# A change to a kernel

A Trainium2 kernel in Tile for eight cores. Each change is traced through the code before it is run; then its result is given, and at the end why.

## The inputs

From the reference program:

~~~python
kernel_name = 'mk_xattn_ffn_d1_seqx_r8_a7a450'
~~~

The reference program's inputs, by name, type and shape, before any split over the cores:

~~~text
x: bfloat16 [16, 128, 256]
ctx_1024: bfloat16 [16, 128, 128]
L0_xattn_Wq: bfloat16 [256, 2048]
L0_xattn_Wk: bfloat16 [128, 2048]
L0_xattn_Wv: bfloat16 [128, 2048]
L0_xattn_Wo: bfloat16 [2048, 256]
L0_xattn_gq: bfloat16 [128]
L0_xattn_gk: bfloat16 [128]
L0_ffn_w_gate: bfloat16 [1024, 256]
L0_ffn_w_up: bfloat16 [1024, 256]
L0_ffn_w_down: bfloat16 [256, 1024]
L0_ffn_ln_weight: bfloat16 [1024]
~~~

## The kernel

This version passes the check below.

~~~python
from contextlib import nullcontext
import concourse.bass as bass
import concourse.tile as tile
from concourse import mybir
from concourse.masks import make_identity
BF = mybir.dt.bfloat16
F32 = mybir.dt.float32
I8 = mybir.dt.int8
ALU = mybir.AluOpType
ACT = mybir.ActivationFunctionType
AX = mybir.AxisListType
ALL = ("core_a", "core_b", "hbm")
GROUPS = [list(range(8))]
MAGIC = 12582912.0
WARM = 0
def input_shard_spec():
    return {
        "x": (ALL, None, None),
        "ctx_1024": (ALL, None, None),
        "L0_xattn_Wv": (None, ALL),
        "L0_xattn_Wo": (ALL, None),
        "L0_ffn_w_gate": (ALL, None),
        "L0_ffn_w_up": (ALL, None),
        "L0_ffn_w_down": (None, ALL),
    }
def bc(ap, n):
    return ap.unsqueeze(2).broadcast_to([ap.shape[0], ap.shape[1], n])
def run(*gens):
    gens = list(gens)
    while gens:
        for gen in list(gens):
            try:
                next(gen)
            except StopIteration:
                gens.remove(gen)
def kernel(tc, ins, outs):
    nc = tc.nc
    v, s, t, g = nc.vector, nc.scalar, nc.tensor, nc.gpsimd
    x, ctx = ins["x"], ins["ctx_1024"]
    Wq, Wk, Wv, Wo = (ins["L0_xattn_" + n] for n in ("Wq", "Wk", "Wv", "Wo"))
    wg, wu, wd, lnw = (ins["L0_ffn_" + n] for n in ("w_gate", "w_up", "w_down", "ln_weight"))
    out = outs[0]
    with tc.sbuf_pool(name="c", bufs=1) as c, tc.sbuf_pool(name="w", bufs=4) as w, \
            tc.psum_pool(name="pp", bufs=6) as pp, tc.psum_pool(name="pt", bufs=1) as pt, \
            tc.psum_pool(name="po", bufs=1) as po:
        x_sb = c.tile([128, 2, 256], BF, name="x_sb")
        ctx_sb = c.tile([128, 2, 128], BF, name="ctx_sb")
        wg_sb = c.tile([128, 256], BF, name="wg_sb")
        wu_sb = c.tile([128, 256], BF, name="wu_sb")
        wd_sb = c.tile([128, 2, 128], BF, name="wd_sb")
        wv_sb = c.tile([128, 256], BF, name="wv_sb")
        wo_sb = c.tile([128, 2, 256], BF, name="wo_sb")
        wk_sb = c.tile([128, 2048], BF, name="wk_sb")
        wq_sb = c.tile([128, 2, 2048], BF, name="wq_sb")
        lnw_sb = c.tile([128, 1024], BF, name="lnw_sb")
        gqk_b = c.tile([128, 2], BF, name="gqk_b")
        wq_v = Wq[:, :].rearrange("(a p) i -> p a i", p=128)
        nc.sync.dma_start(out=x_sb[:], in_=x[:, :, :].rearrange("b p d -> p b d"))
        nc.scalar.dma_start(out=ctx_sb[:], in_=ctx[:, :, :].rearrange("b p d -> p b d"))
        nc.sync.dma_start(out=wk_sb[:, :512], in_=Wk[:, :512])
        nc.scalar.dma_start(out=wq_sb[:, :, 0:512], in_=wq_v[:, :, 0:512])
        nc.sync.dma_start(out=wk_sb[:, 512:], in_=Wk[:, 512:])
        nc.scalar.dma_start(out=wq_sb[:, :, 512:1024], in_=wq_v[:, :, 512:1024])
        s.preload_act_table_set("natural_log_exp_and_others")
        nc.sync.dma_start(out=wg_sb[:], in_=wg[:, :])
        nc.sync.dma_start(out=wu_sb[:], in_=wu[:, :])
        nc.sync.dma_start(out=wd_sb[:], in_=wd[:, :].rearrange("(a p) i -> p a i", p=128))
        nc.sync.dma_start(out=gqk_b[:, 0:1], in_=ins["L0_xattn_gq"][:].unsqueeze(1))
        nc.sync.dma_start(out=gqk_b[:, 1:2], in_=ins["L0_xattn_gk"][:].unsqueeze(1))
        nc.sync.dma_start(out=wq_sb[:, :, 1024:], in_=wq_v[:, :, 1024:])
        nc.sync.dma_start(out=wv_sb[:], in_=Wv[:, :])
        nc.sync.dma_start(out=wo_sb[:], in_=Wo[:, :].rearrange("(a p) i -> p a i", p=128))
        nc.sync.dma_start(out=lnw_sb[:], in_=lnw[:].unsqueeze(0).broadcast_to([128, 1024]))
        warm = c.tile([128, 512], BF, name="warm")
        v.memset(warm[:], 0.0)
        ident = c.tile([128, 128], BF, name="ident")
        make_identity(nc, ident[:])
        ones_b = c.tile([128, 1], BF, name="ones_b")
        v.memset(ones_b[:], 1.0)
        ones_f = c.tile([128, 128], F32, name="ones_f")
        v.memset(ones_f[:], 1.0)
        mhalf = c.tile([128, 1], F32, name="mhalf")
        v.memset(mhalf[:], -0.5)
        half = c.tile([128, 1], F32, name="half")
        v.memset(half[:], 0.5)
        e5 = c.tile([128, 1], F32, name="e5")
        v.memset(e5[:], 1e-5)
        e5d = c.tile([128, 1], F32, name="e5d")
        v.memset(e5d[:], 128e-5)
        magic = c.tile([128, 1], F32, name="magic")
        v.memset(magic[:], MAGIC)
        wsum = c.tile([128, 4], F32, name="wsum")
        v.memset(wsum[:], 0.0)
        wsum_all = c.tile([128, 8, 4], F32, name="wsum_all")
        n_all = c.tile([128, 8, 512], BF, name="n_all")
        w_all = c.tile([128, 8, 768], BF, name="w_all")
        every = [c.tile([128, 8, 256], BF, name=f"every{b}") for b in range(2)]
        wmean = c.tile([128, 4], F32, name="wmean")
        wsc = c.tile([128, 4], F32, name="wsc")
        winv = c.tile([128, 4], F32, name="winv")
        gqk = c.tile([128, 1], F32, name="gqk")
        ctxT = c.tile([128, 2, 128], BF, name="ctxT")
        hT = c.tile([128, 2, 256], BF, name="hT")
        rqk = c.tile([128, 4, 2, 2, 4], F32, name="rqk")
        eT = c.tile([128, 2, 16, 128], BF, name="eT")
        knT = c.tile([128, 2, 16, 128], BF, name="knT")
        qnT = c.tile([128, 2, 16, 128], BF, name="qnT")
        uT = c.tile([128, 2, 16, 128], BF, name="uT")
        x2 = c.tile([128, 2, 256], F32, name="x2")
        fin = c.tile([128, 2, 256], BF, name="fin")
        wps = pp.tile([128, 512], F32, name="u")
        for i in range(8):
            t.matmul(wps[:], lhsT=warm[:, :128], rhs=warm[:], start=True, stop=True)
        with tc.collective(replica_groups=GROUPS, sems=5,
                           shared_outs=[wsum_all[:], n_all[:], w_all[:], every[0][:], every[1][:]]) as cc:
            def gather(i, dst, src):
                cc.remote_dma_broadcast_einops(dst, src, remote_sem=cc.sems[i], repeat="R p f -> S p R f")
            marks = {}
            def head():
                cT_ps = pp.tile([128, 2, 128], BF, name="u")
                for b in range(2):
                    t.transpose(cT_ps[:, b, :], ctx_sb[:, b, :], ident[:])
                v.tensor_copy(out=ctxT[:], in_=cT_ps[:])
                yield
                mv = c.tile([128, 2, 2], F32, name="mv0")
                for b in range(2):
                    st = w.tile([128, 6], F32, name="st")
                    v.bn_stats(out=st[:], in_=x_sb[:, b, :])
                    v.bn_aggr(out=mv[:, b, :], in_=st[:])
                rs = c.tile([128, 2], F32, name="rs0")
                s.activation(out=rs[:], in_=mv[:, :, 1], func=ACT.Ln, bias=e5[:])
                s.activation(out=rs[:], in_=rs[:], func=ACT.Exp, scale=-0.5)
                yield
                for b in range(2):
                    h = w.tile([128, 256], BF, name="h")
                    v.tensor_scalar(out=h[:], in0=x_sb[:, b, :], scalar1=mv[:, b, 0:1], scalar2=rs[:, b:b + 1],
                                    op0=ALU.subtract, op1=ALU.mult)
                    h_ps = pp.tile([128, 2, 128], BF, name="u")
                    for k in range(2):
                        t.transpose(h_ps[:, k, :], h[:, k * 128:(k + 1) * 128], ident[:])
                    last = v.tensor_copy(out=hT[:, :, b * 128:(b + 1) * 128], in_=h_ps[:])
                marks["hT"] = last
                yield
            def weights():
                with tc.issue_after(marks["hT"].ins):
                    v.tensor_reduce(out=wsum[:, 0:1], in_=wg_sb[:], axis=AX.X, op=ALU.add, apply_absolute_value=True)
                    v.tensor_reduce(out=wsum[:, 1:2], in_=wu_sb[:], axis=AX.X, op=ALU.add, apply_absolute_value=True)
                    v.tensor_reduce(out=wsum[:, 2:3], in_=wd_sb[:], axis=AX.XY, op=ALU.add, apply_absolute_value=True)
                    v.scalar_tensor_tensor(out=gqk[:], in0=gqk_b[:, 0:1], scalar=128.0 ** 0.5, in1=gqk_b[:, 1:2], op0=ALU.mult, op1=ALU.mult)
                gather(0, wsum_all[:], wsum[:])
                yield
                wvT_ps = pp.tile([128, 2, 128], BF, name="u")
                for j in range(2):
                    t.transpose(wvT_ps[:, j, :], wv_sb[:, j * 128:(j + 1) * 128], ident[:])
                wvT = c.tile([128, 2, 128], BF, name="wvT")
                v.tensor_copy(out=wvT[:], in_=wvT_ps[:])
                n_ps = pp.tile([128, 2, 256], F32, name="u")
                for j in range(2):
                    t.matmul(n_ps[:, j, :], lhsT=wvT[:, j, :], rhs=wo_sb[:, j, :], start=True, stop=True)
                n_sb = c.tile([128, 512], BF, name="n_sb")
                s.copy(out=n_sb[:], in_=n_ps[:].rearrange("p a b -> p (a b)"))
                gather(1, n_all[:], n_sb[:])
                yield
                yield
                cc.wait_inc(cc.sems[0], 16, acquire=[wsum_all[:]])
                wred = c.tile([128, 4], F32, name="wred")
                v.tensor_reduce(out=wred[:], in_=wsum_all[:].rearrange("p r f -> p f r"), axis=AX.X, op=ALU.add)
                wt_ps = pp.tile([128, 4], F32, name="u")
                t.matmul(wt_ps[:], lhsT=ones_f[:], rhs=wred[:], start=True, stop=True)
                v.tensor_scalar(out=wmean[:], in0=wt_ps[:], scalar1=1.0 / (1024 * 256), scalar2=1e-5, op0=ALU.mult, op1=ALU.max)
                v.reciprocal(out=winv[:], in_=wmean[:])
                g.tensor_scalar(out=wsc[:, 0:2], in0=wmean[:, 0:2], scalar1=1.0 / 127, scalar2=None, op0=ALU.mult)
                g.tensor_scalar(out=wsc[:, 2:4], in0=wmean[:, 1:3], scalar1=1.0 / 127, scalar2=None, op0=ALU.mult)
                g.tensor_scalar(out=wsc[:, 2:3], in0=wsc[:, 2:3], scalar1=1.0 / 32, scalar2=None, op0=ALU.mult)
                yield
                tern = c.tile([128, 3, 256], BF, name="tern")
                for i, src in enumerate((wg_sb[:], wu_sb[:], wd_sb[:].rearrange("p a b -> p (a b)"))):
                    f1 = w.tile([128, 256], F32, name="f1")
                    s.activation(out=f1[:], in_=src, func=ACT.Identity, scale=winv[:, i:i + 1], bias=magic[:])
                    v.tensor_scalar(out=tern[:, i, :], in0=f1[:], scalar1=MAGIC, scalar2=1.0, op0=ALU.subtract, op1=ALU.min)
                yield
                tT_ps = pp.tile([128, 6, 128], BF, name="u")
                for i in range(6):
                    t.transpose(tT_ps[:, i, :], tern[:, i // 2, (i % 2) * 128:(i % 2) * 128 + 128], ident[:])
                ternT = c.tile([128, 768], BF, name="ternT")
                v.tensor_scalar(out=ternT[:], in0=tT_ps[:].rearrange("p a b -> p (a b)"), scalar1=-1.0, scalar2=None, op0=ALU.max)
                gather(2, w_all[:], ternT[:])
                yield
                cc.wait_inc(cc.sems[1], 16, acquire=[n_all[:]])
                cc.wait_inc(cc.sems[2], 16, acquire=[w_all[:]])
            def norms(gr):
                ssp = pt.tile([128, 2, 2, 4], F32, name="t")
                for is_q in (0, 1):
                    for j2 in range(2):
                        kp = pp.tile([128, 2, 256], F32, name="u")
                        for j in range(2):
                            hh = gr * 4 + j2 * 2 + j
                            if is_q:
                                for k in range(2):
                                    t.matmul(kp[:, j, :], lhsT=wq_sb[:, k, hh * 128:(hh + 1) * 128], rhs=hT[:, k, :],
                                             start=k == 0, stop=k == 1)
                            else:
                                t.matmul(kp[:, j, :], lhsT=wk_sb[:, hh * 128:(hh + 1) * 128],
                                         rhs=ctxT[:].rearrange("p b k -> p (b k)"), start=True, stop=True)
                        k2 = w.tile([128, 2, 256], BF, name="k2")
                        s.activation(out=k2[:], in_=kp[:], func=ACT.Square)
                        for j in range(2):
                            for b in range(2):
                                jj = j2 * 2 + j
                                t.matmul(ssp[:, is_q, b, jj:jj + 1], lhsT=k2[:, j, b * 128:(b + 1) * 128],
                                         rhs=ones_b[:], start=True, stop=True)
                    yield
                r = rqk[:, gr, :, :, :].rearrange("p a b j -> p (a b j)")
                s.activation(out=r, in_=ssp[:].rearrange("p a b j -> p (a b j)"), func=ACT.Ln, bias=e5d[:])
                s.activation(out=r, in_=r, func=ACT.Exp, scale=-0.5)
                yield
            kq = {}
            def s1(b, gr):
                cols = slice(gr * 512, (gr + 1) * 512)
                for is_q in (0, 1):
                    kp = pp.tile([128, 4, 128], F32, name="u")
                    if is_q:
                        for k in range(2):
                            t.matmul(kp[:], lhsT=hT[:, k, b * 128:(b + 1) * 128], rhs=wq_sb[:, k, cols], start=k == 0, stop=k == 1)
                    else:
                        t.matmul(kp[:], lhsT=ctxT[:, b, :], rhs=wk_sb[:, cols], start=True, stop=True)
                    kn = w.tile([128, 4, 128], BF, name=f"kn{is_q}")
                    v.tensor_tensor(out=kn[:], in0=kp[:], in1=bc(rqk[:, gr, is_q, b, :], 128), op=ALU.mult)
                    kq[b, gr, is_q] = kn
            def s2(b, gr):
                hs = slice(gr * 4, gr * 4 + 4)
                for is_q in (0, 1):
                    kn = kq[b, gr, is_q]
                    kt = pp.tile([128, 4, 128], BF, name="u")
                    for j in range(4):
                        t.transpose(kt[:, j, :], kn[:, j, :], ident[:])
                    if is_q:
                        s.copy(out=qnT[:, b, hs, :], in_=kt[:])
                    elif b:
                        s.mul(out=knT[:, b, hs, :], in_=kt[:], mul=gqk[:])
                    else:
                        v.tensor_scalar(out=knT[:, b, hs, :], in0=kt[:], scalar1=gqk[:], scalar2=None, op0=ALU.mult)
            def s3(b, gr):
                h0 = gr * 4
                sc = pp.tile([128, 4, 128], F32, name="u")
                for j in range(4):
                    t.matmul(sc[:, j, :], lhsT=qnT[:, b, h0 + j, :], rhs=knT[:, b, h0 + j, :], start=True, stop=True)
                nmx = w.tile([128, 4], BF, name="nmx")
                v.tensor_reduce(out=nmx[:], in_=sc[:], axis=AX.X, op=ALU.max, negate=True)
                kq[b, gr, "m"] = nmx
            def s4(b, gr):
                h0 = gr * 4
                nmx = kq[b, gr, "m"]
                sT = pp.tile([128, 4, 128], F32, name="u")
                for j in range(4):
                    t.matmul(sT[:, j, :], lhsT=knT[:, b, h0 + j, :], rhs=qnT[:, b, h0 + j, :], start=True, stop=False)
                    t.matmul(sT[:, j, :], lhsT=nmx[:, j:j + 1].broadcast_to([128, 128]), rhs=ident[:], start=False, stop=True)
                e = s.activation(out=eT[:, b, h0:h0 + 4, :], in_=sT[:], func=ACT.Exp)
                if (b, gr) == (1, 3):
                    with tc.issue_after(e.ins):
                        s.preload_act_table_set("silu_and_others")
            def s5(b, gr):
                h0 = gr * 4
                up = pp.tile([128, 4, 128], F32, name="u")
                dn = pt.tile([128, 4], F32, name="t")
                for j in range(4):
                    t.matmul(dn[:, j:j + 1], lhsT=eT[:, b, h0 + j, :], rhs=ones_b[:], start=True, stop=True)
                    t.matmul(up[:, j, :], lhsT=eT[:, b, h0 + j, :], rhs=ctx_sb[:, b, :], start=True, stop=True)
                rd = w.tile([128, 4], F32, name="rd")
                v.reciprocal(out=rd[:], in_=dn[:])
                un = w.tile([128, 4, 128], BF, name="un")
                v.tensor_tensor(out=un[:], in0=up[:], in1=bc(rd[:], 128), op=ALU.mult)
                kq[b, gr, "u"] = un
            def s6(b, gr):
                h0 = gr * 4
                un = kq[b, gr, "u"]
                ut = pp.tile([128, 4, 128], BF, name="u")
                for j in range(4):
                    t.transpose(ut[:, j, :], un[:, j, :], ident[:])
                s.copy(out=uT[:, b, h0:h0 + 4, :], in_=ut[:])
            def s7(b, gr):
                if gr == 0:
                    kq[b, "o"] = po.tile([128, 256], F32, name="o")
                op = kq[b, "o"]
                for hh in range(gr * 4, gr * 4 + 4):
                    t.matmul(op[:], lhsT=uT[:, b, hh, :], rhs=n_all[:, hh // 2, (hh % 2) * 256:(hh % 2) * 256 + 256],
                             start=hh == 0, stop=hh == 15)
            def pipe():
                chunks = [(b, gr) for b in range(2) for gr in range(4)]
                stages = [s1, s2, s3, s4, s5, s6, s7]
                for it in range(len(chunks) + len(stages) - 1):
                    for k in range(len(stages) - 1, -1, -1):
                        if 0 <= it - k < len(chunks):
                            stages[k](*chunks[it - k])
                            yield
                    if it < 3:
                        yield from norms(it + 1)
                    yield "it"
            def warm_after(inst, n):
                for _ in range(n):
                    m = t.matmul(kq["warm"][:], lhsT=ident[:], rhs=warm[:], start=True, stop=True)
                    tc.add_manual_dep(m.ins, inst.ins.name, mybir.DependencyInfo(mybir.DependencyClass.Sync, mybir.DependencyReason.DATA),
                                      reason="warm")
            def ffn(b):
                op = kq[b, "o"]
                nw = WARM if b else 0
                if b:
                    kq["warm"] = pt.tile([128, 512], F32, name="t")
                i = v.tensor_tensor(out=x2[:, b, :], in0=op[:], in1=x_sb[:, b, :], op=ALU.add)
                warm_after(i, nw)
                yield
                st = w.tile([128, 6], F32, name="st")
                mv = w.tile([128, 2], F32, name="mv")
                v.bn_stats(out=st[:], in_=x2[:, b, :])
                v.bn_aggr(out=mv[:], in_=st[:])
                rs = w.tile([128, 1], F32, name="rs")
                va = w.tile([128, 1], F32, name="va")
                sd = w.tile([128, 1], F32, name="sd")
                g.tensor_scalar(out=va[:], in0=mv[:, 1:2], scalar1=1e-5, scalar2=None, op0=ALU.add)
                g.tensor_tensor(out=sd[:], in0=va[:], in1=half[:], op=ALU.pow)
                xc = w.tile([128, 256], F32, name="xc")
                i = v.tensor_scalar(out=xc[:], in0=x2[:, b, :], scalar1=mv[:, 0:1], scalar2=None, op0=ALU.subtract)
                warm_after(i, nw)
                am = w.tile([128, 1], F32, name="am")
                v.tensor_reduce(out=am[:], in_=xc[:], axis=AX.X, op=ALU.max, apply_absolute_value=True)
                yield
                v.tensor_scalar(out=am[:], in0=sd[:], scalar1=1e-5, scalar2=am[:], op0=ALU.mult, op1=ALU.max)
                sq = w.tile([128, 1], F32, name="sq")
                v.reciprocal(out=sq[:], in_=am[:])
                f2 = w.tile([128, 256], I8, name="f2")
                xq = w.tile([128, 256], BF, name="xq")
                i = v.tensor_scalar(out=f2[:], in0=xc[:], scalar1=sq[:], scalar2=127.0, op0=ALU.mult, op1=ALU.mult)
                warm_after(i, nw)
                v.tensor_copy(out=xq[:], in_=f2[:])
                xq_ps = pp.tile([128, 2, 128], BF, name="u")
                for k in range(2):
                    t.transpose(xq_ps[:, k, :], xq[:, k * 128:(k + 1) * 128], ident[:])
                xqT = w.tile([128, 2, 128], BF, name="xqT")
                v.tensor_copy(out=xqT[:], in_=xq_ps[:])
                g.tensor_tensor(out=rs[:], in0=va[:], in1=mhalf[:], op=ALU.pow)
                cg = w.tile([128, 4], F32, name="cg")
                g.tensor_scalar(out=cg[:], in0=wsc[:], scalar1=am[:], scalar2=rs[:], op0=ALU.mult, op1=ALU.mult)
                yield
                th = w.tile([128, 1024], F32, name="th")
                p = w.tile([128, 1024], BF, name="p")
                p2 = w.tile([128, 1024], BF, name="p2")
                pw = w.tile([128, 1024], BF, name="pw")
                ss = w.tile([128, 2], F32, name="ssp")
                am2 = w.tile([128, 2], F32, name="am2")
                hv = [slice(0, 512), slice(512, 1024)]
                GU = {}
                for n in range(2):
                    for P, off in (("G", 0), ("U", 256)):
                        ps_ = GU[P, n] = pp.tile([128, 512], F32, name="u")
                        for k in range(2):
                            t.matmul(ps_[:], lhsT=xqT[:, k, :],
                                     rhs=w_all[:, n * 4:n * 4 + 4, off + k * 128:off + k * 128 + 128], start=k == 0, stop=k == 1)
                    s.activation(out=th[:, hv[n]], in_=GU["G", n][:], func=ACT.Silu, scale=cg[:, 0:1])
                    yield
                ce = w.tile([128, 1], F32, name="ce")
                v.reciprocal(out=ce[:], in_=cg[:, 1:2])
                for n in range(2):
                    i = v.tensor_tensor(out=p[:, hv[n]], in0=th[:, hv[n]], in1=GU["U", n][:], op=ALU.mult)
                    warm_after(i, nw)
                    s.activation(out=p2[:, hv[n]], in_=p[:, hv[n]], func=ACT.Square, scale=cg[:, 2:3], accum_out=ss[:, n:n + 1])
                    v.tensor_tensor(out=pw[:, hv[n]], in0=p[:, hv[n]], in1=lnw_sb[:, hv[n]], op=ALU.mult)
                    yield
                for n in range(2):
                    i = v.tensor_reduce(out=am2[:, n:n + 1], in_=pw[:, hv[n]], axis=AX.X, op=ALU.max, apply_absolute_value=True)
                    warm_after(i, nw)
                yield
                ms = w.tile([128, 1], F32, name="ms")
                s2 = w.tile([128, 1], F32, name="s2")
                g.tensor_scalar(out=ms[:], in0=ss[:, 0:1], scalar1=ss[:, 1:2], scalar2=1e-6, op0=ALU.add, op1=ALU.add)
                g.tensor_tensor(out=s2[:], in0=ms[:], in1=half[:], op=ALU.pow)
                g.tensor_scalar(out=s2[:], in0=s2[:], scalar1=ce[:], scalar2=1e-5, op0=ALU.mult, op1=ALU.mult)
                m1 = w.tile([128, 1], F32, name="m1")
                v.scalar_tensor_tensor(out=m1[:], in0=am2[:, 0:1], scalar=am2[:, 1:2], in1=s2[:], op0=ALU.max, op1=ALU.max)
                qs = w.tile([128, 1], F32, name="qs")
                v.reciprocal(out=qs[:], in_=m1[:])
                dq = w.tile([128, 1], F32, name="dq")
                g.tensor_tensor(out=dq[:], in0=ms[:], in1=mhalf[:], op=ALU.pow)
                g.tensor_scalar(out=dq[:], in0=dq[:], scalar1=cg[:, 1:2], scalar2=wsc[:, 3:4], op0=ALU.mult, op1=ALU.mult)
                g.tensor_tensor(out=dq[:], in0=dq[:], in1=m1[:], op=ALU.mult)
                yield
                f3 = w.tile([128, 1024], I8, name="f3")
                hq = w.tile([128, 1024], BF, name="hq")
                hqT = w.tile([128, 8, 128], BF, name="hqT")
                y = pp.tile([128, 256], F32, name="u")
                for n in range(2):
                    i = v.tensor_scalar(out=f3[:, hv[n]], in0=pw[:, hv[n]], scalar1=qs[:], scalar2=127.0, op0=ALU.mult, op1=ALU.mult)
                    warm_after(i, nw)
                    if n:
                        v.tensor_copy(out=hq[:, hv[n]], in_=f3[:, hv[n]])
                    else:
                        s.copy(out=hq[:, hv[n]], in_=f3[:, hv[n]])
                    hq_ps = pp.tile([128, 4, 128], BF, name="u")
                    for i in range(4):
                        t.transpose(hq_ps[:, i, :], hq[:, n * 512 + i * 128:n * 512 + (i + 1) * 128], ident[:])
                    v.tensor_copy(out=hqT[:, n * 4:n * 4 + 4, :], in_=hq_ps[:])
                    yield
                for i in range(8):
                    t.matmul(y[:], lhsT=hqT[:, i, :], rhs=w_all[:, i, 512:768], start=i == 0, stop=i == 7)
                v.scalar_tensor_tensor(out=fin[:, b, :], in0=y[:], scalar=dq[:], in1=x2[:, b, :], op0=ALU.mult, op1=ALU.add)
                gather(3 + b, every[b][:], fin[:, b, :])
                yield
            def store(b):
                cc.wait_inc(cc.sems[3 + b], 16, acquire=[every[b][:]])
                nc.sync.dma_start(out=out[:, :, :].rearrange("(r b) p d -> p r b d", r=8)[:, :, b, :], in_=every[b][:])
            def steps(gen, n):
                for _ in range(n):
                    next(gen, None)
                    yield
            fw, f0 = weights(), ffn(0)
            run(head())
            run(norms(0), steps(fw, 2))
            p = pipe()
            for it in range(14):
                with tc.high_priority() if it >= 9 else nullcontext():
                    for m in p:
                        if m == "it":
                            break
                if 1 <= it:
                    next(fw, None)
                if it >= 10:
                    next(f0, None)
            with tc.high_priority():
                for m in p:
                    pass
            run(f0, ffn(1))
            store(0)
            store(1)
~~~

## The check

Each version is built for the chip and then run in the instruction-level simulator with its race detector on. The run must end, and the outputs must be finite and agree with the reference within bounds. A version can fail by a data race, a semaphore race, a deadlock, NaN or inf, wrong values, a read of memory that it has not written, or a refusal by the build. The simulator fills memory that was never written with NaN and refuses most reads of bytes that still belong to an earlier tile. Tile gives a tile its slot at its first write; tiles of one tag take their slots in the order in which the code first writes them, while other ready work may be reordered; a deadlock over slots is found when the kernel is built.

## Change 1, to the kernel above

~~~diff
--- before.py
+++ after.py
@@ -77,6 +77,8 @@
         make_identity(nc, ident[:])
         ones_b = c.tile([128, 1], BF, name="ones_b")
         v.memset(ones_b[:], 1.0)
+        ones_bb = c.tile([128, 128], BF, name="ones_bb")
+        v.memset(ones_bb[:], 1.0)
         ones_f = c.tile([128, 128], F32, name="ones_f")
         v.memset(ones_f[:], 1.0)
         mhalf = c.tile([128, 1], F32, name="mhalf")
@@ -101,7 +103,6 @@
         gqk = c.tile([128, 1], F32, name="gqk")
         ctxT = c.tile([128, 2, 128], BF, name="ctxT")
         hT = c.tile([128, 2, 256], BF, name="hT")
-        rqk = c.tile([128, 4, 2, 2, 4], F32, name="rqk")
         eT = c.tile([128, 2, 16, 128], BF, name="eT")
         knT = c.tile([128, 2, 16, 128], BF, name="knT")
         qnT = c.tile([128, 2, 16, 128], BF, name="qnT")
@@ -188,58 +189,34 @@
                 yield
                 cc.wait_inc(cc.sems[1], 16, acquire=[n_all[:]])
                 cc.wait_inc(cc.sems[2], 16, acquire=[w_all[:]])
-            def norms(gr):
-                ssp = pt.tile([128, 2, 2, 4], F32, name="t")
-                for is_q in (0, 1):
-                    for j2 in range(2):
-                        kp = pp.tile([128, 2, 256], F32, name="u")
-                        for j in range(2):
-                            hh = gr * 4 + j2 * 2 + j
-                            if is_q:
-                                for k in range(2):
-                                    t.matmul(kp[:, j, :], lhsT=wq_sb[:, k, hh * 128:(hh + 1) * 128], rhs=hT[:, k, :],
-                                             start=k == 0, stop=k == 1)
-                            else:
-                                t.matmul(kp[:, j, :], lhsT=wk_sb[:, hh * 128:(hh + 1) * 128],
-                                         rhs=ctxT[:].rearrange("p b k -> p (b k)"), start=True, stop=True)
-                        k2 = w.tile([128, 2, 256], BF, name="k2")
-                        s.activation(out=k2[:], in_=kp[:], func=ACT.Square)
-                        for j in range(2):
-                            for b in range(2):
-                                jj = j2 * 2 + j
-                                t.matmul(ssp[:, is_q, b, jj:jj + 1], lhsT=k2[:, j, b * 128:(b + 1) * 128],
-                                         rhs=ones_b[:], start=True, stop=True)
-                    yield
-                r = rqk[:, gr, :, :, :].rearrange("p a b j -> p (a b j)")
-                s.activation(out=r, in_=ssp[:].rearrange("p a b j -> p (a b j)"), func=ACT.Ln, bias=e5d[:])
-                s.activation(out=r, in_=r, func=ACT.Exp, scale=-0.5)
-                yield
             kq = {}
             def s1(b, gr):
-                cols = slice(gr * 512, (gr + 1) * 512)
                 for is_q in (0, 1):
                     kp = pp.tile([128, 4, 128], F32, name="u")
-                    if is_q:
-                        for k in range(2):
-                            t.matmul(kp[:], lhsT=hT[:, k, b * 128:(b + 1) * 128], rhs=wq_sb[:, k, cols], start=k == 0, stop=k == 1)
-                    else:
-                        t.matmul(kp[:], lhsT=ctxT[:, b, :], rhs=wk_sb[:, cols], start=True, stop=True)
-                    kn = w.tile([128, 4, 128], BF, name=f"kn{is_q}")
-                    v.tensor_tensor(out=kn[:], in0=kp[:], in1=bc(rqk[:, gr, is_q, b, :], 128), op=ALU.mult)
-                    kq[b, gr, is_q] = kn
+                    for j in range(4):
+                        cols = slice((gr * 4 + j) * 128, (gr * 4 + j + 1) * 128)
+                        if is_q:
+                            for k in range(2):
+                                t.matmul(kp[:, j, :], lhsT=wq_sb[:, k, cols], rhs=hT[:, k, b * 128:(b + 1) * 128],
+                                         start=k == 0, stop=k == 1)
+                        else:
+                            t.matmul(kp[:, j, :], lhsT=wk_sb[:, cols], rhs=ctxT[:, b, :], start=True, stop=True)
+                    k2 = w.tile([128, 4, 128], BF, name="k2")
+                    s.activation(out=k2[:], in_=kp[:], func=ACT.Square)
+                    kq[b, gr, is_q] = kp, k2
             def s2(b, gr):
                 hs = slice(gr * 4, gr * 4 + 4)
                 for is_q in (0, 1):
-                    kn = kq[b, gr, is_q]
-                    kt = pp.tile([128, 4, 128], BF, name="u")
-                    for j in range(4):
-                        t.transpose(kt[:, j, :], kn[:, j, :], ident[:])
+                    kp, k2 = kq[b, gr, is_q]
+                    sp = pp.tile([128, 4, 128], F32, name="u")
+                    t.matmul(sp[:], lhsT=ones_bb[:], rhs=k2[:], start=True, stop=True)
+                    r = w.tile([128, 4, 128], F32, name="r")
+                    s.activation(out=r[:], in_=sp[:], func=ACT.Ln, bias=e5d[:])
+                    s.activation(out=r[:], in_=r[:], func=ACT.Exp, scale=-0.5)
                     if is_q:
-                        s.copy(out=qnT[:, b, hs, :], in_=kt[:])
-                    elif b:
-                        s.mul(out=knT[:, b, hs, :], in_=kt[:], mul=gqk[:])
+                        v.tensor_tensor(out=qnT[:, b, hs, :], in0=kp[:], in1=r[:], op=ALU.mult)
                     else:
-                        v.tensor_scalar(out=knT[:, b, hs, :], in0=kt[:], scalar1=gqk[:], scalar2=None, op0=ALU.mult)
+                        v.scalar_tensor_tensor(out=knT[:, b, hs, :], in0=kp[:], scalar=gqk[:], in1=r[:], op0=ALU.mult, op1=ALU.mult)
             def s3(b, gr):
                 h0 = gr * 4
                 sc = pp.tile([128, 4, 128], F32, name="u")
@@ -277,7 +254,7 @@
                 ut = pp.tile([128, 4, 128], BF, name="u")
                 for j in range(4):
                     t.transpose(ut[:, j, :], un[:, j, :], ident[:])
-                s.copy(out=uT[:, b, h0:h0 + 4, :], in_=ut[:])
+                v.tensor_copy(out=uT[:, b, h0:h0 + 4, :], in_=ut[:])
             def s7(b, gr):
                 if gr == 0:
                     kq[b, "o"] = po.tile([128, 256], F32, name="o")
@@ -293,8 +270,6 @@
                         if 0 <= it - k < len(chunks):
                             stages[k](*chunks[it - k])
                             yield
-                    if it < 3:
-                        yield from norms(it + 1)
                     yield "it"
             def warm_after(inst, n):
                 for _ in range(n):
@@ -413,15 +388,13 @@
                     yield
             fw, f0 = weights(), ffn(0)
             run(head())
-            run(norms(0), steps(fw, 2))
             p = pipe()
             for it in range(14):
                 with tc.high_priority() if it >= 9 else nullcontext():
                     for m in p:
                         if m == "it":
                             break
-                if 1 <= it:
-                    next(fw, None)
+                next(fw, None)
                 if it >= 10:
                     next(f0, None)
             with tc.high_priority():
~~~

### Trace

1. The diff, hunk by hunk.
 - `ones_bb`, [128,128] BF of ones, is added in pool `c`.
 - `rqk` (64 F32 per partition, 256 bytes) goes.
 - `norms` goes, with its `ssp` tile of tag "t" and its `k2`.
 - `s1` forms q and k transposed into `kp` (pool `pp`, tag "u", one bank), squares them into `k2`, and keeps both in `kq`.
 - `s2` gains `sp` (tag "u") and `r` (pool `w`, F32), and writes `qnT` and `knT` on the Vector engine. The tags `kn0`, `kn1` and `kt` go.
 - `s6` evacuates `ut` with `v.tensor_copy`.
 - `pipe` loses `yield from norms(it + 1)`.
 - `run(norms(0), steps(fw, 2))` goes, and `next(fw, None)` now runs at every `it` from 0.

2. Arithmetic of `s1` and `s2`. For chunk (0,0), j = 0, `lhsT=wk_sb[:, 0:128]`, `rhs=ctxT[:, 0, :]` gives kp[d, key].
 - For q, k = 0 and k = 1 accumulate in `kp[:, j, :]`, and group j closes before j+1 starts. Clearing the bank's bits at each new start therefore harms nothing.
 - `lhsT=ones_bb[:]` with `rhs=k2[:]` puts the sum over d on every partition, 512 columns, one bank.
 - Ln with `bias=e5d[:]`, then Exp with `scale=-0.5`, gives the former factor. `gqk` is [128,1] indexed by d, which is now the partition of `kp`.
 - The last chunk (1,3) takes columns 1536 to 2047, inside 2048. The values agree with the old form.

3. Operand legality. `v.tensor_tensor(... in0=kp[:], in1=r[:] ...)` and the `scalar_tensor_tensor` each have one tensor from PSUM and one from SBUF. The Trainium skill's PSUM page limits a Vector instruction to one PSUM tensor input, and that is kept. Outputs are BF in SBUF. `v.tensor_copy` from `ut` reads BF from PSUM at aligned offsets. All are legal.

4. SBUF space. `r` takes 4 × 2048 = 8192 bytes. `kn0` and `kn1` free 2 × 4 × 1024 = 8192. `k2` stays 1024 bytes per slot. `ones_bb` adds 256 and `rqk` frees 256. The net change is zero.

5. PSUM slots: can holding `kp` from `s1` of one trip to `s2` of the next close a cycle over six slots?
 - In trip 6 the "u" order is ut, up, sT, sc, sp, sp, then kp, kp, with two older `kp` live at its start. That leaves four slots for the first four tiles, each released by its own evacuation.
 - `sp` is released by its Ln, and the old `kp` by the Vector multiply after Exp. Neither depends on a later tile.
 - `w` tags `k2` and `r` use two per chunk of four slots. No cycle appears.

6. Is `gqk` written before `s2` reads it? In trip 0 the pipe does `s1(0,0)`, then `next(fw)` runs the first segment of `weights`, which contains `v.scalar_tensor_tensor(out=gqk[:], ...)`. `s2(0,0)` comes in trip 1. That read follows its writer. `marks["hT"]` is set by `run(head())` earlier, so the `issue_after` there has its instruction.

7. The schedule of `weights` must be counted, because two early calls were removed and only one was added. The segments by call are:
 - 1: `wsum`, `gqk`, `gather(0, ...)`.
 - 2: `wvT`, `n_ps`, `gather(1, n_all[:], n_sb[:])`.
 - 3: only the second bare `yield`.
 - 4: `cc.wait_inc(cc.sems[0], 16, ...)`, `wmean`, `wsc`.
 - 5: `tern`.
 - 6: `ternT`, `gather(2, ...)`.
 - 7: `cc.wait_inc(cc.sems[1], 16, acquire=[n_all[:]])` and the wait for `w_all`.

 Before the change, calls 1 and 2 came from `steps(fw, 2)`, and trips 1, 2, 3, 4, 5 made calls 3 to 7. The wait on `sems[1]` was thus traced in trip 5. After the change trip 0 makes call 1, trip 3 makes call 4, and trip 6 makes call 7.

8. When is `n_all` first read? `stages` has seven entries, so `s7` is k = 6 and runs when `it - k` = 0, that is `it` = 6, as the first stage of that trip. The trip's loop is `for m in p: if m == "it": break`, followed by `next(fw, None)`. So `s7(0,0)` is traced before call 7.
 - It issues four matmuls, hh = 0..3, with `rhs=n_all[:, hh // 2, ...]`, reading rows 0 and 1 of `n_all`.
 - The bytes are written by remote broadcasts from the eight cores, and completion is signalled only by `cc.sems[1]` reaching 16.

9. Does another line order those matmuls behind the arrivals?
 - The local `gather(1, ...)` is traced earlier in trip 1, but its completion says nothing about data that another core sends.
 - The waits traced by trip 6 cover `sems[0]` alone, which signals `wsum_all`. A peer sends `wsum` before its `n_sb`, so that wait proves nothing about `n_all`.
 - `uT` comes from local work only.
 - The later wait's `acquire=[n_all[:]]` can order accesses traced after it, not the four before it. The Trainium skill's DMA page says landed data is known only by the full semaphore count.

 The incoming remote write and the TensorE read of `n_all` are therefore unordered.

10. Remaining places. `w_all` is read first in `ffn(0)`, started at `it >= 10`, and its wait is in trip 6, so it holds. `wsc` is written in trip 3. `every` and the stores are untouched. Later `s7` calls, from trip 7, follow the wait.

11. Weighing. The arithmetic, space and slots hold. The one fault is certain in program order: `s7(0,0)` reads `n_all` ahead of its `wait_inc`. A race detector would report the remote write against the matmul read whatever the arrival time. If the data came late, the same read could instead show as unwritten memory, which is less likely because the broadcast is issued about five trips earlier. The forecast is a data race on `n_all`.

Verdict before the run: it fails with a data race (chance of passing: 4 in 100).

### Result

The version failed with a data race.

~~~text
concourse.bass_interp.WorkerRaceCondition: Worker process crashed during simulation: 1 (exit code 1), 2 (exit code 1), 3 (exit code 1), 4 (exit code 1), 5 (exit code 1), 6 (exit code 1), 7 (exit code 1), 8 (exit code 1)
Worker 1 raised bass_rust.RaceCondition: Multi-core race on n_all_162: prior op issued by core 0, current op issued by core 0 (detected on core 0)
READ(n_all_162) without proper synchronization with prior op WRITE(n_all_162) that updates collective_1_88 to 6, but this READ only waited on collective_1_88 >= 0.
Prior Instruction I-279 :  PL RemoteDMABroadcastHostgenTriggerAnt wait:S[Activation_88]>=11 out=[dt.bfloat16@n_all_162_set:[[4096, 128], [1, 4096]]] in=[dt.bfloat16@n_sb_277_set:[[512, 128], [1, 512]]] contiguous_bytes=1024 remote_sem=102 remote_sem_name=collective_1_88 local_sem_update=SyncUpdate(sync_type='semaphore', id=120, ant_name='DMAHOSTGEN2_88', update_mode='sem-add-imm', update_value=16, update_reg=None) src_stride_d=0 src_stride_i=262144 src_stride_j=0 dst_stride_s=1024 dst_stride_i=262144 dst_stride_j=0 dim_i=128 dim_j=1 dst_shared=False cce=0 cce_dtype=0 replica_group_size=8 port_ [cut]
Current Instruction I-523 :  PE Matmult wait:S[DMAHOSTGEN2_88]>=16 out=[dt.float32@o_522_set:[[256, 128], [1, 256]]] in=[dt.bfloat16@n_all_162_set:[[4096, 128], [1, 256]], dt.bfloat16@uT_175_set:[[4096, 128], [1, 128]]] start_tensor_calc=True stop_tensor_calc=False tile_size=(128, 128) tile_position=(0, 0) ldweights=False  layer=timed_kernel
Prior Instruction Traceback:
File "kernel.py", line 397, in kernel
next(fw, None)
File "kernel.py", line 163, in weights
gather(1, n_all[:], n_sb[:])
File "kernel.py", line 118, in gather
cc.remote_dma_broadcast_einops(dst, src, remote_sem=cc.sems[i], repeat="R p f -> S p R f")
~~~

## Trying a fix

Steps 7 to 9 found this. I-523, reading `n_all_162` for `o_522`, is a matmul of `s7(0,0)`. Its `DMAHOSTGEN2_88>=16` is the local count of broadcast I-279; `collective_1_88`, raised to 6, was awaited at 0. The repair must announce `sems[1]` before trip 6.

~~~diff
--- before.py
+++ after.py
@@ -389,4 +389,5 @@
             fw, f0 = weights(), ffn(0)
             run(head())
+            next(fw, None)
             p = pipe()
             for it in range(14):
~~~

One call of `weights` before the pipe makes trip 0 call 2 and trip 5 call 7, so both waits precede `s7(0,0)` in trip 6. `marks["hT"]` is already set. The new risk is `tag="u"`: `wvT_ps`, `n_ps`, `wt_ps` and `tT_ps` each come one trip earlier among held `kp` tiles, but each is released by its own evacuation. No tile is added. A hidden second fault in the rewritten stages remains possible, though none shows in their arithmetic. Chance of passing: 88 in 100.

The patched version passed the check.

The run confirms that one earlier call removes the race and that the slots still suffice; the patched version was not run on a chip. The patch cures the fault: the read gets a real wait. It keeps every part of the change and gives up only the later placing of the `weights` segments. The cause's "must announce `sems[1]` before trip 6" is too strict: a place inside trip 6, ahead of `s7(0,0)`, would also do. No other place needs mending.

## Why change 1 failed

By the tools' settled rule, `wait_inc` executes nothing by default and, of the accesses of the acquired buffer, makes only the later ones wait. Before the change, call 7 in trip 5 protected these reads. The printed pair is core 0's own push, which the local count may cover. But hh = 2 reads row 1 of `n_all`, and nothing orders a peer's push before that read, so on a chip late data would give wrong sums (not run).

The trace in hindsight. The forecast was right. Steps 7 and 8 decided it, and both hold. Step 1 has a slip of naming: `kt` was a tile of tag "u", not a tag of its own; no later step rests on it. The first result settles step 11's choice between a race and a read of unwritten memory. Step 5's slot question was settled as far as the build goes once the simulation started. The patched version's pass bears out the values and the slots, with the segments of `weights` one trip earlier than in the version traced.

To carry over. When a change removes or adds `next` calls on a generator that holds `wait_inc` lines, recount which trip traces each wait and check that it precedes the first read or write of the acquired buffer that must follow the arrivals; by default the declaration protects only later accesses.
